# A change to a kernel

A Trainium2 kernel in raw Bass. Each change is traced through the code before it is run; then its result is given, and at the end why.

## The inputs

From the reference program:

~~~python
kernel_name = 'mk_seq_postln_d1_jaxref_r8_02c4b4'
_drawn_inputs = setup_inputs
def setup_inputs(seed: int=0):
    np.random.seed(seed)
    _w = jnp.asarray
    def _L0_attn_setup():
        import jax, jax.numpy as jnp
        import numpy as np
        DIM = 128
        HEADS = 16
        DIM_HEAD = DIM // HEADS
        LATENT = DIM // 4
        SCALE = DIM_HEAD ** (-0.5)
        key = jax.random.key(seed)
        ks = jax.random.split(key, 8)
        B, S = (2, 256)
        init = lambda k, shape, fan_in: jax.random.normal(k, shape, jnp.float32) * fan_in ** (-0.5)
        return {'x': jax.random.normal(ks[0], (B, S, DIM), jnp.float32), 'Wq': init(ks[1], (DIM, DIM), DIM), 'bq': jnp.zeros((DIM,), jnp.float32), 'Wl': init(ks[2], (DIM, LATENT), DIM), 'bl': jnp.zeros((LATENT,), jnp.float32), 'Wk': init(ks[3], (LATENT, DIM), LATENT), 'bk': jnp.zeros((DIM,), jnp.float32), 'Wv': init(ks[4], (LATENT, DIM), LATENT), 'bv': jnp.zeros((DIM,), jnp.float32), 'Wo': init(ks[5], (DIM, DIM), DIM), 'bo': jnp.zeros((DIM,), jnp.float32)}
    _L0_attn_in = _L0_attn_setup()
    def _L0_ffn_setup():
        import jax, jax.numpy as jnp
        import numpy as np
        B, L, H, E, FF, C = (4, 256, 128, 8, 512, 2)
        key = jax.random.key(seed)
        ks = jax.random.split(key, 6)
        s = 0.02
        return {'x': jax.random.normal(ks[0], (B, L, H), dtype=jnp.float32), 'Wg': jax.random.normal(ks[1], (H, E), dtype=jnp.float32) * s, 'W1': jax.random.normal(ks[2], (E, H, FF), dtype=jnp.float32) * s, 'b1': jnp.zeros((E, FF), dtype=jnp.float32), 'W2': jax.random.normal(ks[3], (E, FF, H), dtype=jnp.float32) * s, 'b2': jnp.zeros((E, H), dtype=jnp.float32)}
    _L0_ffn_in = _L0_ffn_setup()
    _d = {'L0_attn_x': _L0_attn_in['x'], 'L0_attn_Wq': _L0_attn_in['Wq'], 'L0_attn_bq': _L0_attn_in['bq'], 'L0_attn_Wl': _L0_attn_in['Wl'], 'L0_attn_bl': _L0_attn_in['bl'], 'L0_attn_Wk': _L0_attn_in['Wk'], 'L0_attn_bk': _L0_attn_in['bk'], 'L0_attn_Wv': _L0_attn_in['Wv'], 'L0_attn_bv': _L0_attn_in['bv'], 'L0_attn_Wo': _L0_attn_in['Wo'], 'L0_attn_bo': _L0_attn_in['bo'], 'L0_ffn_Wg': _L0_ffn_in['Wg'], 'L0_ffn_W1': _L0_ffn_in['W1'], 'L0_ffn_b1': _L0_ffn_in['b1'], 'L0_ffn_W2': _L0_ffn_in['W2'], 'L0_ffn_b2': _L0_ffn_in['b2']}
    _x0 = _d['L0_attn_x']
    _d['L0_attn_x'] = jax.random.normal(jax.random.fold_in(jax.random.key(seed), 1), (16, 256, 128), dtype=_x0.dtype)
    del _x0
    return _d
def setup_inputs(seed=0):
    import zlib
    import numpy as np
    out = dict(_drawn_inputs(seed))
    spreads = {'L0_attn_bq': (0.0, 0.436),
     'L0_attn_bl': (0.0, 0.1),
     'L0_attn_bk': (0.0, 0.8),
     'L0_attn_bv': (0.0, 0.1),
     'L0_attn_bo': (0.0, 0.1),
     'L0_ffn_b1': (0.0, 0.427),
     'L0_ffn_b2': (0.0, 0.1)}
    factors = {}
    for name, (base, spread) in spreads.items():
        noise = np.random.default_rng([zlib.crc32(name.encode()), seed]).standard_normal(out[name].shape)
        drawn = base * np.exp(spread * noise) if base else spread * noise
        out[name] = jnp.asarray(drawn.astype(out[name].dtype))
    for name, factor in factors.items():
        out[name] = (out[name] * factor).astype(out[name].dtype)
    return out
~~~

## The kernel

This version passes the check below. Parts that the changes do not touch are left out, as marked.

~~~python
from contextlib import ExitStack
import concourse.bass as bass
from concourse import mybir
P = 128
ALU = mybir.AluOpType
ACT = mybir.ActivationFunctionType
AX = mybir.AxisListType.X
F32 = mybir.dt.float32
F32R = mybir.dt.float32r
BF16 = mybir.dt.bfloat16
F16 = mybir.dt.float16
I32 = mybir.dt.int32
U32 = mybir.dt.uint32
BATCHES, SEQ, D = 16, 256, 128
HEADS, DH, LATENT = 16, 8, 32
EXPERTS, FF = 8, 512
TOKENS = BATCHES * SEQ
CAPACITY = TOKENS * 2 // EXPERTS
TILES = TOKENS // P
PAIRS = BATCHES // 2
NPART = TILES * EXPERTS
SCALE = DH ** -0.5
EPS = 1e-5
NR = NG = 4
TERMS = 3
GATED = D + EXPERTS
CHUNKS = CAPACITY // P
SEARCH_STEPS = 12
FBLK = FF // P
HOT_PARTS = 8
ID_BASE = TOKENS // 2
PREP_AT = {0: "xT", 1: "q", 2: "latent", 4: "k", 12: "v"}
MAX_AT = {3: "max3", 7: "max0", 9: "max1", 13: "max2"}
TAIL_AT = {5: "norm0", 6: "norm1", 8: "oT", 10: "y", 14: "xcT", 15: "logits"}
BANK = {"xT": 0, "latent": 0, "q": 1, "k": 0, "v": 1, "max3": 1, "max0": 1, "max1": 1, "max2": 0,
        "norm0": 1, "norm1": 0, "oT": 0, "y": 0, "xcT": 1, "logits": 0}
READS = {"latent": "xT", "q": "xT", "k": "latent", "v": "latent", "oT": "norm0", "y": "oT", "logits": "xcT"}
FIRST_BANK = [k % 3 for k in range(HEADS - 1)] + [1]
FIRST_AGO = [next(a for a in range(1, 5) if FIRST_BANK[(k - a) % HEADS] == FIRST_BANK[k]) for k in range(HEADS)]
def half_jobs(prep, this, nxt, tail):
    jobs = {}
    if prep:
        jobs.update(PREP_AT)
    jobs.update({s: j for s, j in MAX_AT.items() if (this if j == "max3" else nxt)})
    if tail:
        jobs.update(TAIL_AT)
    return sorted(jobs.items())
def uses(jobs):
    return [sum(BANK[j] == bank for j in jobs) for bank in range(2)]
PROLOGUE = list(PREP_AT.values()) + ["max0", "max1", "max2"]
FIRST = [half_jobs(True, True, True, False), half_jobs(False, True, True, True)]
MIDDLE = [half_jobs(True, True, True, True), half_jobs(False, True, True, True)]
LAST = [half_jobs(False, True, True, True), half_jobs(False, True, False, True)]
N_FIRST, N_MIDDLE, N_LAST = (uses([j for h in body for _, j in h]) for body in (FIRST, MIDDLE, LAST))
BASE_FIRST = uses(PROLOGUE)
BASE_MIDDLE = [b + n for b, n in zip(BASE_FIRST, N_FIRST)]
BASE_LAST = [b + (PAIRS - 2) * n for b, n in zip(BASE_MIDDLE, N_MIDDLE)]
BASE_END = [b + n for b, n in zip(BASE_LAST, N_LAST)]
def numbers(jobs, base):
    base, out = list(base), {}
    for job in jobs:
        out[job] = base[BANK[job]]
        base[BANK[job]] = base[BANK[job]] + 1
    return out
class Half:
    def __init__(self, n, side, first=False, last=False):
        self.n, self.side, self.b = n, side, 2 * n + side
# ... lines 68 to 74 left out
        before = uses([j for _, j in body[0]]) if side else [0, 0]
        self.side_0 = numbers([j for _, j in body[0]], base)
        self.uses = numbers([j for _, j in body[side]], [b + k for b, k in zip(base, before)])
        self.jobs = dict(body[side])
        self.after = (side + 1) % 2
        self.after_pair = n + side
def passed(engine, waits):
    engine.sem_inc(waits, 1)
def run_pairs(engine, body, last_pairs=1):
    for side in range(2):
        body(Half(0, side, first=True))
    with engine.Fori(1, PAIRS - last_pairs) as n:
        for side in range(2):
            body(Half(n, side))
    for n in range(PAIRS - last_pairs, PAIRS):
        for side in range(2):
            body(Half(n, side, last=(n == PAIRS - 1)))
def post_ln_layer(nc, x, Wq, bq, Wl, bl, Wk, bk, Wv, bv, Wo, bo, Wg, W1, b1, W2, b2, out):
    with ExitStack() as ctx:
        def sb(name, shape, dt=F32):
            return ctx.enter_context(nc.sbuf_tensor(name, shape, dt))
        def psum(name, shape):
            return ctx.enter_context(nc.psum_tensor(name, shape, F32))
        def sem(name):
            return ctx.enter_context(nc.semaphore(name))
        q_split = nc.dram_tensor("q_split", [PAIRS, NR, TERMS, DH, NG, 2, SEQ], F32, kind="Internal").ap()
        k_split = nc.dram_tensor("k_split", [PAIRS, NR, TERMS, DH, NG, 2, SEQ], F32, kind="Internal").ap()
        x1_table = nc.dram_tensor("x1_table", [TOKENS, GATED], F32, kind="Internal").ap()
        summed = nc.dram_tensor("summed", [TOKENS, D], F32, kind="Internal").ap()
        token_list = nc.dram_tensor("token_list", [EXPERTS, CAPACITY], U32, kind="Internal").ap()
        banks = psum("banks", [P, 8, 512])
        ps_first, ps_job = banks[:, 0:3], banks[:, 3:5]
        ps_second = banks[:, 5:7]
        ps_pv = banks[:, 7].rearrange("p (r i) -> p r i", r=2)
        ps_up, ps_turn = banks[:, 0:4], banks[:, 4]
        ps_a = ps_job[:, 0]
        ident = sb("ident", [P, P])
# ... lines 112 to 126 left out
        x_pair, xT = sb("x_pair", [P, 4, D]), sb("xT", [P, 2 * SEQ])
# ... lines 128 to 131 left out
        q_hi, q_lo = sb("q_hi", [P, 2 * SEQ], F32R), sb("q_lo", [P, 2 * SEQ], F32R)
        v_stage = sb("v_stage", [P, 4, D])
        v_ones = sb("v_ones", [P, 2, 2, HEADS, 32])
        q_stack = sb("q_stack", [P, 2, NR, NG, SEQ], F32R)
        k_first = sb("k_first", [P, 2, NG, SEQ], F32R)
        k_second = sb("k_second", [P, 2, NG, SEQ], F32R)
        row_max = sb("row_max", [P, NR, 2 * NG])
        shift_t = sb("shift_t", [2 * NG, NR, P], F32R)
        probs = sb("probs", [P, 8, 2 * SEQ])
        oT_raw = sb("oT_raw", [P, NR, SEQ])
        den = sb("den", [P, 2, HEADS])
        o_nat, oT = sb("o_nat", [P, 2, D]), sb("oT", [P, SEQ])
        resid, xc = sb("resid", [P, 2, D]), sb("xc", [P, 2, D])
        stats, mean_var = sb("stats", [P, 2, 6]), sb("mean_var", [P, 2, 2])
        xcT = sb("xcT", [P, SEQ])
        xc_all = sb("xc_all", [P, TILES, D])
        var_all, rstd = sb("var_all", [P, TILES]), sb("rstd", [P, TILES])
        logits = sb("logits", [P, TILES, EXPERTS])
        late_in = sem("late_in")
        weights_in, consts_set, perm_done = sem("weights_in"), sem("consts_set"), sem("perm_done")
# ... lines 152 to 155 left out
        rows_biased, latent_one, k_kept = sem("rows_biased"), sem("latent_one"), sem("k_kept")
        hi_done, k_cut, q_cut = sem("hi_done"), sem("k_cut"), sem("q_cut")
        split_stored = sem("split_stored")
        q_in = [sem(f"q_in{r}") for r in range(NR)]
        k_first_in = [sem(f"k_first_in{s}") for s in range(2)]
        shift_in = [sem(f"shift_in{r}") for r in range(NR)]
        first_full, first_free = sem("first_full"), sem("first_free")
        second_full, exp_done = sem("second_full"), sem("exp_done")
        v_ready, pv_done, o_copied = sem("v_ready"), sem("pv_done"), sem("o_copied")
        den_done, stats_done, mv_done = sem("den_done"), sem("stats_done"), sem("mv_done")
        pool_waits, act_waits, dve_waits = sem("pool_waits"), sem("act_waits"), sem("dve_waits")
        shift_ones, indices_set, own, own_loop = sem("shift_ones"), sem("indices_set"), sem("own"), sem("own_loop")
        var_kept, centred, xc_kept = sem("var_kept"), sem("centred"), sem("xc_kept")
        lg = sb("lg", [P, TILES, EXPERTS])
        lgT = sb("lgT", [P, 2 * P])
        abs_col, abs_row, bound = sb("abs_col", [P, 1]), sb("abs_row", [1, 1]), sb("bound", [1, 1])
        bound_col = sb("bound_col", [P, 1])
        quarters, widths = sb("quarters", [P, SEARCH_STEPS + 1, 4]), sb("widths", [P, SEARCH_STEPS + 1, 4])
        thr, next_thr = sb("thr", [P, 4]), sb("next_thr", [P, 4])
# ... lines 175 to 222 left out
        block = ctx.enter_context(nc.Block())
        def last_free(engine, job, uses_of):
            number = uses_of[job]
            if not (type(number) is int and number == 0):
                engine.wait_ge(job_free[BANK[job]], number)
        def made(engine, job, uses_of):
            engine.wait_ge(job_full[BANK[job]], uses_of[job] + 1)
        def copied_out(engine, job, uses_of):
            engine.wait_ge(job_free[BANK[job]], uses_of[job] + 1)
# ... lines 232 to 234 left out
        N_WEIGHTS, N_LATE = 8, 5
        QT = TILES // 4
        @block.sync
        def _(sp):
# ... lines 239 to 251 left out
            def store_split(pair):
                for cut, parts, dram in ((q_cut, (q_hi, q_hi, q_lo), q_split), (k_cut, (k_hi, k_lo, k_hi), k_split)):
                    sp.wait_ge(cut, pair + 1)
                    for t, part in enumerate(parts):
                        sp.dma_start(dram[pair, :, t].rearrange("r d g s i -> r (d g s i)"),
                                     part[:].bitcast(F32)).then_inc(split_stored, 16)
            def load_k(pair, side):
                for r in range(NR):
                    sp.dma_start(k_first[32 * r + DH:32 * r + 32, side].rearrange("p g i -> p (g i)").bitcast(F32),
                                 k_split[pair, r, :, :, :, side].rearrange("t d g i -> (t d) g i")
                                 ).then_inc(k_first_in[side], 16)
            def load_x(pair):
                sp.dma_start(x_pair[:], x_tiled[:, bass.ds(4 * pair, 4)]).then_inc(x_pair_in, 16)
            def load_q(pair, side, r):
                sp.dma_start(q_stack[32 * r + DH:32 * r + 32, side, r].rearrange("p g i -> p (g i)").bitcast(F32),
                             q_split[pair, r, :, :, :, side].rearrange("t d g i -> (t d) g i")).then_inc(q_in[r], 16)
            def load_shift(job, uses_of, side):
                r = int(job[3])
                copied_out(sp, job, uses_of)
                sp.dma_start(q_stack[32 * r:32 * r + 1, side, r].rearrange("p g i -> p (g i)").bitcast(F32),
                             shift_t[:, r, :].bitcast(F32)).then_inc(shift_in[r], 16)
            STORES = 16 * 2 * TERMS
# ... lines 274 to 308 left out
            def load_expert(e, side):
                sp.dma_start(w1_buf[:, side], W1[e]).then_inc(w_in[side], 16)
                sp.dma_start(w2_buf[:, side], W2[e].rearrange("(c f) h -> f c h", f=P)).then_inc(w_in[side], 16)
# ... lines 312 to 335 left out
        def _(pool):
            g = nc.gpsimd
            g.memset(ident[:], 0.0).then_inc(hi_done, 1)
            pool.wait_ge(hi_done, 1)
            g.affine_select(out=ident[:], in_=ident[:], compare_op=ALU.not_equal, fill=1.0, base=0,
                            pattern=[[-1, P]], channel_multiplier=1).then_inc(consts_set, 1)
            g.memset(ones[:], 1.0).then_inc(consts_set, 1)
            g.memset(eps_col[:], EPS).then_inc(consts_set, 1)
            g.memset(q_stack[:].bitcast(F32), 0.0).then_inc(consts_set, 1)
            g.memset(k_first[:].bitcast(F32), 0.0).then_inc(consts_set, 1)
            g.memset(v_ones[:], 0.0).then_inc(hi_done, 1)
            pool.wait_ge(hi_done, 2)
            g.memset(v_ones[:, :, :, :, DH:DH + 1], 1.0).then_inc(consts_set, 1)
            def split(uses_of):
                for job, full, hi, lo_, done in (("q", q_full, q_hi, q_lo, q_cut), ("k", k_full, k_hi, k_lo, k_cut)):
                    copied_out(pool, job, uses_of)
                    passed(pool, pool_waits)
                    g.tensor_tensor(lo_[:], full, hi[:].bitcast(F32), ALU.subtract).then_inc(done, 1)
            def copy_v(batch, side):
                passed(pool, pool_waits)
                src = v_stage[:, 2 * side:2 * side + 2].rearrange("p j (h d) -> p j h d", h=HEADS)
                g.tensor_copy(v_ones[:, side, :, :, 0:DH], src).then_inc(v_ready, 1)
            def keep_centred(batch):
                pool.wait_ge(centred, 2 * batch + 2)
                passed(pool, pool_waits)
                g.tensor_copy(xc_all[:, bass.ds(2 * batch, 2)], xc[:]).then_inc(xc_kept, 1)
            g.iota(part_i[:], pattern=[[0, 2]], base=0, channel_multiplier=1).then_inc(indices_set, 1)
            g.iota(col_i[:, 0], pattern=[[0, 16], [1, EXPERTS]], base=0, channel_multiplier=0).then_inc(indices_set, 1)
            g.iota(col_i[:, 1], pattern=[[1, 16], [0, EXPERTS]], base=0, channel_multiplier=0).then_inc(indices_set, 1)
            g.iota(iota32_i[:], pattern=[[1, 32]], base=0, channel_multiplier=0).then_inc(indices_set, 1)
            g.iota(token_i[:], pattern=[[P, TILES]], base=-ID_BASE, channel_multiplier=1).then_inc(indices_set, 1)
# ... lines 367 to 378 left out
            def half(h):
                if h.side == 0:
                    if h.prev:
                        pool.wait_ge(pv_done, 4 * h.b)
                    copy_v(h.b + 1, 1)
                    if h.prep:
                        split(h.uses)
                elif h.ahead:
                    pool.wait_ge(pv_done, 4 * h.b)
                    copied_out(pool, "v", h.side_0)
                    copy_v(h.b + 1, 0)
# ... lines 390 to 393 left out
            for q in range(HOT_PARTS):
                ts = slice(q * TILES // HOT_PARTS, (q + 1) * TILES // HOT_PARTS)
                pool.wait_ge(hot_b_made, q + 1)
                ids = token_id[:, ts].unsqueeze(2).unsqueeze(3).to_broadcast([P, TILES // HOT_PARTS, EXPERTS, 32])
                g.tensor_tensor(hot_b[:, ts], hot_b[:, ts], ids, ALU.mult).then_inc(hot_id_made, 1)
            pool.wait_ge(index_in, 16)
            pool.wait_ge(table_out, 16)
# ... lines 401 to 441 left out
        def _(act):
            s = nc.scalar
            act.wait_ge(weights_in, 16 * N_WEIGHTS)
            act.dma_start(rows[:, :, 0:D], x_tiled).then_inc(rows_in, 16)
            def evacuate(job, uses_of):
                if job not in ("xT", "latent", "k", "q", "v", "oT", "xcT"):
                    return
                made(act, job, uses_of)
                bank = ps_job[:, BANK[job]]
                if job == "xT":
                    ins = s.copy(xT[:], bank)
                elif job == "latent":
                    ins = s.activation(latT[0:LATENT], bank[0:LATENT], ACT.Identity, bias=bl_col[:, 0:1])
                elif job in ("k", "q"):
                    full, hi, col = (k_full, k_hi, bk_col) if job == "k" else (q_full, q_hi, bq_col)
                    s.activation(hi[:], bank, ACT.Identity, bias=col[:, 0:1])
                    ins = s.activation(full, bank, ACT.Identity, bias=col[:, 0:1])
                elif job == "v":
                    ins = s.copy(v_stage[:].rearrange("p a b -> p (a b)"), bank)
                elif job == "oT":
                    ins = s.copy(oT[:], bank[:, 0:SEQ])
                else:
                    ins = s.copy(xcT[:], bank[:, 0:SEQ])
                ins.then_inc(job_free[BANK[job]], 1)
            def keep_k(pair, side):
                act.wait_ge(k_first_in[side], 64 * (pair + 1))
                s.activation(k_second[:, side], k_first[:, side], ACT.Identity,
                             bias=shift_rows[:, 0:1]).then_inc(k_kept, 1)
            act.wait_ge(consts_set, 3)
            s.activation(warm[:], eps_col[:, 0:1], ACT.Exp).then_inc(warmed, 1)
            act.wait_ge(bias_out, 1)
            act.wait_ge(shift_ones, 1 + NR)
            in_prologue = numbers(PROLOGUE, [0, 0])
            for job in PROLOGUE:
                evacuate(job, in_prologue)
            keep_k(0, 0)
            def half(h):
                for k in range(HEADS):
                    r, gg = divmod(k, NG)
                    head = 16 * h.b + k
                    if k in h.jobs:
                        job = h.jobs[k]
                        if job in ("k", "q"):
                            act.wait_ge(k_cut if job == "k" else q_cut, h.n + 1)
                            act.wait_ge(split_stored, 16 * 2 * TERMS * (h.n + 1))
                        if job == "v":
                            act.wait_ge(v_ready, h.b + 2)
                        evacuate(job, h.uses)
                    act.wait_ge(second_full, head + 1)
                    if gg == 0 and (h.prev or r >= 2):
                        act.wait_ge(pv_done, 4 * h.b + r - 1)
                    s.activation(probs[:, 4 * (r % 2) + gg], ps_second[:, k % 2], ACT.Exp,
                                 scale=SCALE).then_inc(exp_done, 1)
                    if k == 5 and h.nxt:
                        keep_k(h.after_pair, h.after)
                    if k == 11:
                        act.wait_ge(pv_done, 4 * h.b + 2)
                        if h.prev:
                            made(act, "norm1", h.uses)
                        s.copy(oT_raw[:, 0:2].rearrange("p r i -> p (r i)"),
                               ps_pv.rearrange("p r i -> p (r i)")).then_inc(o_copied, 1)
            run_pairs(act, half)
            at_end = numbers(TAIL_AT.values(), BASE_END)
            evacuate("oT", at_end)
            evacuate("xcT", at_end)
            act.wait_ge(var_kept, BATCHES)
            s.activation(rstd[:], var_all[:], ACT.Sqrt, bias=eps_col[:, 0:1]).then_inc(var_rooted, 1)
            act.wait_ge(rstd_made, 1)
            act.wait_ge(xc_kept, BATCHES)
            with act.Fori(0, TILES) as t:
                s.activation(rows[:, bass.ds(t, 1), 0:D].rearrange("p o d -> p (o d)"),
                             xc_all[:, bass.ds(t, 1)].rearrange("p o d -> p (o d)"),
                             ACT.Copy, scale=rstd[:, bass.ds(t, 1)]).then_inc(rows_scaled, 1)
            act.wait_ge(lg_made, 1)
            s.activation(rows[:, :, D:GATED], lg[:], ACT.Sigmoid).then_inc(gates_made, 1)
            act.wait_ge(b1_out, 1)
            def gelu(n, blk):
                for f in range(FBLK):
                    act.wait_ge(up_full, 16 * n + 4 * blk + f + 1)
                    if f == 0 and not (type(n) is int and blk < 2):
                        act.wait_ge(down_full, 4 * n + blk - 1)
                    passed(act, act_waits)
                    s.activation(hT[:, blk % 2, f], ps_up[:, f], ACT.Gelu,
                                 bias=b1_cols[:, bass.ds(FBLK * (2 * n + blk // 2) + f, 1)]).then_inc(gelu_done, 1)
# ... lines 526 to 530 left out
            def normalise(q):
                act.wait_ge(f_biased, q + 1)
                for t in range(QT * q, QT * (q + 1)):
                    s.activation(xc_all[:, t], xc_all[:, t], ACT.Identity, scale=f_rstd[:, t:t + 1],
                                 bias=f_bias[:, t:t + 1]).then_inc(f_done, 1)
            for q in range(4):
                act.wait_ge(f_averaged, QT * (q + 1))
                s.activation(f_sd[:, q * QT:(q + 1) * QT].unsqueeze(2), f_mv[:, q * QT:(q + 1) * QT, 1:2], ACT.Sqrt,
                             bias=eps_col[:, 0:1]).then_inc(f_rooted, 1)
# ... lines 540 to 543 left out
        def _(pe):
            t_ = nc.tensor
            pe.wait_ge(weights_in, 16 * N_WEIGHTS)
            pe.wait_ge(consts_set, 2)
            pe.wait_ge(perm_done, 4)
            pe.wait_ge(latent_one, 1)
            for i in range(2):
                mm = t_.matmul(ps_pv[:, 0, i:i + 1], bias_perm[:, i], ones[0:1, 0:1], start=True, stop=True)
            mm.then_inc(bias_made, 1)
            def run_job(job, uses_of, batch, tail_batch=None):
                last_free(pe, job, uses_of)
                if job in READS:
                    copied_out(pe, READS[job], uses_of)
                if job == "oT":
                    copied_out(pe, "norm1", uses_of)
                bank = ps_job[:, BANK[job]]
                if job == "xT":
                    pe.wait_ge(x_pair_in, 16 * (batch + 1))
                    for c in range(4):
                        mm = t_.transpose(bank[:, c * P:(c + 1) * P], x_pair[:, c], ident[:])
                elif job == "latent":
                    mm = t_.matmul(bank[0:LATENT, :], wl[:], xT[:], start=True, stop=True)
                elif job == "k":
                    mm = t_.matmul(bank, wk[:], latT[0:LATENT], start=True, stop=True)
                elif job == "q":
                    mm = t_.matmul(bank, wq[:], xT[:], start=True, stop=True)
                elif job == "v":
                    for c in range(4):
                        o = bank[:, c * D:(c + 1) * D]
                        mm = t_.matmul(o, latT[:, c * P:(c + 1) * P], wv[:], start=True, stop=True)
                elif job.startswith("max"):
                    r = int(job[3])
                    pe.wait_ge(first_free, 16 * batch + 4 * (r + 1))
                    mm = t_.transpose(bank[0:2 * NG, 0:P], row_max[:, r], ident[:])
                elif job.startswith("norm"):
                    i = int(job[4])
                    pe.wait_ge(o_copied, 2 * tail_batch + 2)
                    for r in range(NR):
                        mm = t_.transpose(bank[:, r * P:(r + 1) * P], oT_raw[:, r, i * P:(i + 1) * P], ident[:])
                elif job == "oT":
                    for i in range(2):
                        mm = t_.transpose(bank[:, i * P:(i + 1) * P], o_nat[:, i], ident[:])
                elif job == "y":
                    for i in range(2):
                        o = bank[:, i * D:(i + 1) * D]
                        mm = t_.matmul(o, oT[:, i * P:(i + 1) * P], wo[:], start=True, stop=True)
                elif job == "xcT":
                    pe.wait_ge(centred, 2 * tail_batch + 2)
                    for i in range(2):
                        mm = t_.transpose(bank[:, i * P:(i + 1) * P], xc[:, i], ident[:])
                else:
                    for i in range(2):
                        mm = t_.matmul(bank[:, i * EXPERTS:(i + 1) * EXPERTS], xcT[:, i * P:(i + 1) * P], wg[:],
                                       start=True, stop=True)
                mm.then_inc(job_full[BANK[job]], 1)
            def first_pass(batch, side, pair, k, fresh):
                r, gg = divmod(k, NG)
# ... lines 601 to 605 left out
                    pe.wait_ge(first_free, 16 * batch + k - FIRST_AGO[k] + 1)
                for i in range(2):
                    o = ps_first[:, FIRST_BANK[k], i * SEQ:(i + 1) * SEQ]
                    mm = t_.matmul(o, q_stack[:, side, r, gg, i * P:(i + 1) * P], k_first[:, side, gg],
                                   start=True, stop=True)
                mm.then_inc(first_full, 1)
            def pv(batch, side, r):
                for j in range(2):
                    for gg in range(NG):
                        mm = t_.matmul(ps_pv[32 * gg:32 * gg + 32, r % 2], v_ones[:, side, j, NR * r + gg],
                                       probs[:, 4 * (r % 2) + gg, j * SEQ:(j + 1) * SEQ],
                                       start=(j == 0), stop=(j == 1), tile_position=(0, 32 * gg))
                mm.then_inc(pv_done, 1)
            in_prologue = numbers(PROLOGUE, [0, 0])
            for job in PREP_AT.values():
                run_job(job, in_prologue, 0)
            pe.wait_ge(bias_out, 1)
            for k in range(HEADS):
                if k in MAX_AT and MAX_AT[k] != "max3":
                    run_job(MAX_AT[k], in_prologue, 0)
                first_pass(0, 0, 0, k, True)
            def half(h):
                for k in range(HEADS):
# ... lines 629 to 643 left out
                    if h.prev or k >= 2:
                        pe.wait_ge(exp_done, 16 * h.b + k - 1)
                    for j in range(2):
                        mm = t_.matmul(ps_second[:, k % 2, j * SEQ:(j + 1) * SEQ],
                                       k_second[:, h.side, gg, j * P:(j + 1) * P],
                                       q_stack[:, h.side, r, gg], start=True, stop=True)
                    mm.then_inc(second_full, 1)
                    if k == 2 and h.prev:
                        pe.wait_ge(exp_done, 16 * h.b)
                        pv(h.b - 1, 1 - h.side, 3)
                    if k in (6, 10, 14):
                        group = k // 4 - 1
                        pe.wait_ge(exp_done, 16 * h.b + 4 * (group + 1))
                        if group == 0:
                            pe.wait_ge(v_ready, h.b + 1)
                            if h.prev:
                                pe.wait_ge(o_copied, 2 * h.b)
                        if group == 2:
                            pe.wait_ge(o_copied, 2 * h.b + 1)
                        pv(h.b, h.side, group)
            run_pairs(pe, half)
            pe.wait_ge(exp_done, 16 * BATCHES)
            pv(BATCHES - 1, 1, 3)
            at_end = numbers(TAIL_AT.values(), BASE_END)
            for job in TAIL_AT.values():
                run_job(job, at_end, None, BATCHES - 1)
            dv = [0]
            def dve_step(n=1):
                dv[0] += n
                pe.wait_ge(dve_a, dv[0])
            pe.wait_ge(late_in, 16 * N_LATE)
            t_.transpose(ps_second[:, 0, 0:EXPERTS * FBLK], b1_rows[:],
                         ident[0:EXPERTS * FBLK, 0:EXPERTS * FBLK]).then_inc(pe_a, 1)
            dve_step()
            for i in range(2):
                mm = t_.transpose(ps_a[:, i * P:(i + 1) * P], lg[:, 16 * i:16 * i + 16].rearrange("p t e -> p (t e)"), ident[:])
            mm.then_inc(pe_a, 1)
            dve_step()
            t_.transpose(ps_pv[0:1, 0, 0:P], abs_col[:], ident[:]).then_inc(pe_a, 1)
            dve_step()
            t_.matmul(ps_a[:, 0:1], ones[0:1, :], bound[:], start=True, stop=True).then_inc(pe_a, 1)
            for n in range(SEARCH_STEPS):
                pe.wait_ge(counted, 3 * n + 3)
                t_.matmul(ps_pv[:, 0, 0:3], same_eb[:], counts[:], start=True, stop=True).then_inc(totalled, 1)
            dve_step()
            t_.matmul(ps_a[:, 0:2 * EXPERTS], ones[:], lo_hi[:].rearrange("p a e -> p (a e)"), start=True,
                      stop=True).then_inc(pe_a, 1)
            dve_step()
            t_.matmul(ps_pv[:, 0, 0:EXPERTS], ones_b[:], gt_sum[:], start=True, stop=True).then_inc(pe_a, 1)
            def prefix(mask, which):
                flat = mask[:].rearrange("p t e -> p (t e)")
                for i in range(2):
                    mm = t_.matmul(ps_pv[:, 1, i:i + 1], flat[:, i * P:(i + 1) * P], ones_b[:, 0:1], start=True, stop=True)
                mm.then_inc(pe_a, 1)
                dve_step()
                t_.matmul(ps_a[:, 0:NPART], upper_b[:], flat, start=True, stop=False, skip_group_check=True)
# ... lines 700 to 703 left out
                t_.matmul(ps_a[:, P:2 * P], second, before_b[:], start=False, stop=True,
                          skip_group_check=True).then_inc(pe_a, 1)
            dve_step()
            prefix(tie, 0)
            dve_step()
            prefix(sel, 1)
            for t in range(TILES):
# ... lines 711 to 713 left out
                for q in range(2):
                    mm = t_.matmul(ps_second[:, q, 0:P], hot_a[:, t, 4 * q:4 * q + 4].rearrange("p e s -> p (e s)"),
                                   hot_b[:, t, 4 * q:4 * q + 4].rearrange("p e s -> p (e s)"),
                                   start=(t == 0), stop=(t == TILES - 1))
            mm.then_inc(pe_a, 1)
            def turn(n, blk):
                side, hb = divmod(blk, 2)
                pe.wait_ge(taken_in[blk], 64 * (n + 1))
                if not (type(n) is int and n == 0 and blk == 0):
                    pe.wait_ge(turned_copied, 4 * n + blk)
                for c in range(4):
                    mm = t_.transpose(ps_turn[:, c * P:(c + 1) * P], taken[:, side, 4 * hb + c, 0:D], ident[:])
                mm.then_inc(turned, 1)
            def up(n, blk, fs):
                side = blk // 2
                if fs[0] == 0:
                    if blk % 2 == 0:
                        pe.wait_ge(w_in[side], 32 * (n + 1))
                    pe.wait_ge(turned_copied, 4 * n + blk + 1)
                for f in fs:
                    if not (type(n) is int and n == 0 and blk == 0):
                        pe.wait_ge(gelu_done, 16 * n + 4 * blk + f - 3)
                    t_.matmul(ps_up[:, f], w1_buf[:, side, f * P:(f + 1) * P], takenT[:, blk % 2],
                              start=True, stop=True).then_inc(up_full, 1)
            def down(n, blk, early):
                side = blk // 2
                pe.wait_ge(gelu_done, 16 * n + 4 * blk + 4)
                if not early:
                    pe.wait_ge(y_summed, 4 * n + blk - 1)
                for c in range(4):
                    for f in range(FBLK):
                        mm = t_.matmul(ps_second[:, blk % 2, c * P:(c + 1) * P], hT[:, blk % 2, f, c * P:(c + 1) * P],
                                       w2_buf[:, side, f], start=(f == 0), stop=(f == FBLK - 1))
                mm.then_inc(down_full, 1)
            pe.wait_ge(found, 1)
            def four_blocks(n, begin):
                turn(n, 0)
                if not begin:
                    down(n - 1, 3, False)
                up(n, 0, (0, 1))
                for blk in range(1, 4):
                    turn(n, blk)
                    up(n, blk - 1, (2, 3))
                    up(n, blk, (0,))
                    down(n, blk - 1, begin and blk < 3)
                    up(n, blk, (1,))
                up(n, 3, (2, 3))
# ... lines 761 to 765 left out
        def _(dve):
# ... lines 767 to 771 left out
            for nat, perm in ((wq_nat[:], wq[:]), (wk_nat[:], wk[:]), (bias_rows[:, 0], bias_perm[:, 0]),
                              (bias_rows[:, 1], bias_perm[:, 1])):
                v.tensor_copy(perm.rearrange("p (r d g) -> p r d g", r=NR, g=NG),
                              nat.rearrange("p (r g d) -> p r d g", r=NR, g=NG)).then_inc(perm_done, 1)
            for r in range(NR):
                v.memset(shift_rows[32 * r:32 * r + 1], 1.0).then_inc(shift_ones, 1)
            dve.wait_ge(bias_made, 1)
            v.tensor_copy(bq_col[:], ps_pv[:, 0, 0:1])
            v.tensor_copy(bk_col[:], ps_pv[:, 0, 1:2]).then_inc(bias_out, 1)
            def take_maxima(batch, k):
                r, gg = divmod(k, NG)
                dve.wait_ge(first_full, 16 * batch + k + 1)
                v.tensor_reduce(row_max[:, r, 2 * gg:2 * gg + 2],
                                ps_first[:, FIRST_BANK[k]].rearrange("p (i j) -> p i j", i=2),
                                AX, ALU.max).then_inc(first_free, 1)
            def evacuate(job, uses_of, batch, tail):
                if job in ("xT", "latent", "k", "q", "v", "oT", "xcT"):
                    return
                made(dve, job, uses_of)
                bank = ps_job[:, BANK[job]]
                if job.startswith("max"):
                    r = int(job[3])
                    if not (type(batch) is int and batch == 0):
                        dve.wait_ge(shift_in[r], 16 * batch)
                    ins = v.tensor_scalar(shift_t[:, r], bank[0:2 * NG, 0:P], -1.0, None, ALU.mult)
                elif job.startswith("norm"):
                    i = int(job[4])
                    heads = bank.rearrange("p (h c) -> p h c", c=32)
                    v.reciprocal(den[:, i].unsqueeze(2), heads[:, :, DH:DH + 1]).then_inc(den_done, 1)
                    dve.wait_ge(den_done, 2 * tail + i + 1)
                    ins = v.tensor_tensor(o_nat[:, i].rearrange("p (h d) -> p h d", d=DH), heads[:, :, 0:DH],
                                          den[:, i].unsqueeze(2).to_broadcast([P, HEADS, DH]), ALU.mult)
                elif job == "y":
                    if not (type(tail) is int and tail == 0):
                        dve.wait_ge(centred, 2 * tail)
                    else:
                        dve.wait_ge(rows_biased, 1)
                    ins = v.tensor_tensor(resid[:], bank[:, 0:2 * D].rearrange("p (i d) -> p i d", i=2),
                                          rows[:, bass.ds(2 * tail, 2), 0:D], ALU.add)
                else:
                    ins = v.tensor_copy(logits[:, bass.ds(2 * tail, 2)],
                                        bank[:, 0:2 * EXPERTS].rearrange("p (i e) -> p i e", i=2))
                ins.then_inc(job_free[BANK[job]], 1)
            def finish(stage, uses_of, tail):
                if stage == 0:
                    copied_out(dve, "y", uses_of)
                    for i in range(2):
                        v.bn_stats(stats[:, i], resid[:, i]).then_inc(stats_done, 1)
                elif stage == 1:
                    dve.wait_ge(stats_done, 2 * tail + 2)
                    passed(dve, dve_waits)
                    for i in range(2):
                        v.bn_aggr(mean_var[:, i], stats[:, i]).then_inc(mv_done, 1)
                else:
                    dve.wait_ge(mv_done, 2 * tail + 2)
                    if not (type(tail) is int and tail == 0):
                        dve.wait_ge(xc_kept, tail)
                    for i in range(2):
                        v.tensor_scalar(xc[:, i], resid[:, i], mean_var[:, i, 0:1], None,
                                        ALU.subtract).then_inc(centred, 1)
                    v.tensor_copy(var_all[:, bass.ds(2 * tail, 2)].unsqueeze(2), mean_var[:, :, 1:2]).then_inc(var_kept, 1)
            sent, chained = [0], [0]
            def for_pe(ins):
                sent[0] += 1
                ins.then_inc(dve_a, 1)
                dve.wait_ge(dve_a, sent[0])
            def link(ins):
                chained[0] += 1
                ins.then_inc(own, 1)
                dve.wait_ge(own, chained[0])
            for n in range(SEARCH_STEPS + 1):
# ... lines 843 to 859 left out
            def half(h):
                for k in range(HEADS):
                    if k in h.jobs:
                        job = h.jobs[k]
                        evacuate(job, h.uses, h.b if job == "max3" else h.b + 1, h.b - 1)
                    if h.nxt:
                        take_maxima(h.b + 1, k)
                    if k in (10, 11, 12) and h.prev:
                        finish(k - 10, h.uses, h.b - 1)
                    if k == 3 and h.prev:
                        dve.wait_ge(pv_done, 4 * h.b)
                        v.tensor_copy(oT_raw[:, 2:4], ps_pv).then_inc(o_copied, 1)
            run_pairs(dve, half)
            dve.wait_ge(pv_done, 4 * BATCHES)
            v.tensor_copy(oT_raw[:, 2:4], ps_pv).then_inc(o_copied, 1)
            at_end = numbers(TAIL_AT.values(), BASE_END)
            for job in TAIL_AT.values():
                evacuate(job, at_end, None, BATCHES - 1)
                if job == "y":
                    for stage in range(3):
                        finish(stage, at_end, BATCHES - 1)
            read = [0]
            def from_pe():
                read[0] += 1
                dve.wait_ge(pe_a, read[0])
            dve.wait_ge(var_rooted, 1)
            v.reciprocal(rstd[:], rstd[:]).then_inc(rstd_made, 1)
            dve.wait_ge(rstd_made, 1)
            v.tensor_tensor(lg[:], logits[:], rstd[:].unsqueeze(2).to_broadcast([P, TILES, EXPERTS]),
                            ALU.mult).then_inc(lg_made, 1)
            dve.wait_ge(lg_made, 1)
            for_pe(v.memset(abs_row[:], 0.0))
# ... lines 892 to 956 left out
            def scales(q):
                part = slice(QT * q, QT * (q + 1))
                dve.wait_ge(f_rooted, q + 1)
                v.reciprocal(f_rstd[:, part], f_sd[:, part]).then_inc(f_inverted, 1)
                dve.wait_ge(f_inverted, q + 1)
                v.scalar_tensor_tensor(out=f_bias[:, part].unsqueeze(2), in0=f_mv[:, part, 0:1], scalar=-1.0,
                                       in1=f_rstd[:, part].unsqueeze(2), op0=ALU.mult, op1=ALU.mult).then_inc(f_biased, 1)
            def copy_turned(n, blk):
                dve.wait_ge(turned, 4 * n + blk + 1)
                v.tensor_copy(takenT[:, blk % 2], ps_turn).then_inc(turned_copied, 1)
                if blk % 2:
                    side = blk // 2
                    e = 2 * n + side
                    if not (type(n) is int and n == 0):
                        dve.wait_ge(y_made, 8 * (e - 2) + 8)
                    v.tensor_copy(gates[:, side].unsqueeze(2), taken[:, side, :, bass.ds(D + e, 1)]).then_inc(gates_kept, 1)
# ... lines 973 to 1009 left out
_INS = ['L0_attn_x', 'L0_attn_Wq', 'L0_attn_bq', 'L0_attn_Wl', 'L0_attn_bl', 'L0_attn_Wk', 'L0_attn_bk',
        'L0_attn_Wv', 'L0_attn_bv', 'L0_attn_Wo', 'L0_attn_bo', 'L0_ffn_Wg', 'L0_ffn_W1', 'L0_ffn_b1',
        'L0_ffn_W2', 'L0_ffn_b2']
def kernel(**inputs):
# ... lines 1014 to 1019 left out
    for name in _INS:
        a = _np.ascontiguousarray(inputs[name])
        arrays[f"in_{name}"] = a
        args.append(nc.dram_tensor(f"in_{name}", a.shape, _mybir.dt.from_np(a.dtype), kind="ExternalInput").ap())
    out = nc.dram_tensor("out", (BATCHES, SEQ, D), F32, kind="ExternalOutput").ap()
# ... lines 1025 to 1027 left out
~~~

## The check

Each version is built for the chip and then run in the instruction-level simulator with its race detector on. The run must end, and the outputs must be finite and agree with the reference within bounds. A version can fail by a data race, a semaphore race, a deadlock, NaN or inf, wrong values, a read of memory that it has not written, or a refusal by the build. The simulator fills memory that was never written with NaN and refuses most reads of bytes that still belong to an earlier tile.

## Change 1, to the kernel above

~~~diff
--- before.py
+++ after.py
@@ -30,11 +30,12 @@
 HOT_PARTS = 8
 ID_BASE = TOKENS // 2
 PREP_AT = {0: "xT", 1: "q", 2: "latent", 4: "k", 12: "v"}
-MAX_AT = {3: "max3", 7: "max0", 9: "max1", 13: "max2"}
-TAIL_AT = {5: "norm0", 6: "norm1", 8: "oT", 10: "y", 14: "xcT", 15: "logits"}
-BANK = {"xT": 0, "latent": 0, "q": 1, "k": 0, "v": 1, "max3": 1, "max0": 1, "max1": 1, "max2": 0,
-        "norm0": 1, "norm1": 0, "oT": 0, "y": 0, "xcT": 1, "logits": 0}
-READS = {"latent": "xT", "q": "xT", "k": "latent", "v": "latent", "oT": "norm0", "y": "oT", "logits": "xcT"}
+MAX_AT = {3: "max3", 6: "max0", 9: "max1", 13: "max2"}
+TAIL_AT = {5: "norm", 8: "oT", 10: "y", 14: "xcT", 15: "logits"}
+BANK = {"xT": 0, "q": 1, "latent": 0, "max3": 1, "k": 0, "norm": 1, "max0": 0, "oT": 1, "max1": 0, "y": 1, "v": 0,
+        "max2": 1, "xcT": 0, "logits": 1}
+READS = {"latent": "xT", "q": "xT", "k": "latent", "v": "latent", "oT": "norm", "y": "oT", "logits": "xcT"}
+OFFSET, SLOT = [0, DH + 1, 2 * (DH + 1), 0], [0, 0, 0, 1]
 FIRST_BANK = [k % 3 for k in range(HEADS - 1)] + [1]
 FIRST_AGO = [next(a for a in range(1, 5) if FIRST_BANK[(k - a) % HEADS] == FIRST_BANK[k]) for k in range(HEADS)]
 def half_jobs(prep, this, nxt, tail):
@@ -138,7 +139,7 @@
         row_max = sb("row_max", [P, NR, 2 * NG])
         shift_t = sb("shift_t", [2 * NG, NR, P], F32R)
         probs = sb("probs", [P, 8, 2 * SEQ])
-        oT_raw = sb("oT_raw", [P, NR, SEQ])
+        oT_raw = sb("oT_raw", [P, 2, SEQ])
         den = sb("den", [P, 2, HEADS])
         o_nat, oT = sb("o_nat", [P, 2, D]), sb("oT", [P, SEQ])
         resid, xc = sb("resid", [P, 2, D]), sb("xc", [P, 2, D])
@@ -162,6 +163,7 @@
         first_full, first_free = sem("first_full"), sem("first_free")
         second_full, exp_done = sem("second_full"), sem("exp_done")
         v_ready, pv_done, o_copied = sem("v_ready"), sem("pv_done"), sem("o_copied")
+        o_scaled = sem("o_scaled")
         den_done, stats_done, mv_done = sem("den_done"), sem("stats_done"), sem("mv_done")
         pool_waits, act_waits, dve_waits = sem("pool_waits"), sem("act_waits"), sem("dve_waits")
         shift_ones, indices_set, own, own_loop = sem("shift_ones"), sem("indices_set"), sem("own"), sem("own_loop")
@@ -345,7 +347,10 @@
             g.memset(k_first[:].bitcast(F32), 0.0).then_inc(consts_set, 1)
             g.memset(v_ones[:], 0.0).then_inc(hi_done, 1)
             pool.wait_ge(hi_done, 2)
-            g.memset(v_ones[:, :, :, :, DH:DH + 1], 1.0).then_inc(consts_set, 1)
+            for r in range(NR):
+                at = OFFSET[r] + DH
+                ins = g.memset(v_ones[:, :, :, NG * r:NG * r + NG, at:at + 1], 1.0)
+            ins.then_inc(consts_set, 1)
             def split(uses_of):
                 for job, full, hi, lo_, done in (("q", q_full, q_hi, q_lo, q_cut), ("k", k_full, k_hi, k_lo, k_cut)):
                     copied_out(pool, job, uses_of)
@@ -354,7 +359,9 @@
             def copy_v(batch, side):
                 passed(pool, pool_waits)
                 src = v_stage[:, 2 * side:2 * side + 2].rearrange("p j (h d) -> p j h d", h=HEADS)
-                g.tensor_copy(v_ones[:, side, :, :, 0:DH], src).then_inc(v_ready, 1)
+                for r in range(NR):
+                    heads = slice(NG * r, NG * r + NG)
+                    g.tensor_copy(v_ones[:, side, :, heads, OFFSET[r]:OFFSET[r] + DH], src[:, :, heads]).then_inc(v_ready, 1)
             def keep_centred(batch):
                 pool.wait_ge(centred, 2 * batch + 2)
                 passed(pool, pool_waits)
@@ -485,7 +492,7 @@
                             act.wait_ge(k_cut if job == "k" else q_cut, h.n + 1)
                             act.wait_ge(split_stored, 16 * 2 * TERMS * (h.n + 1))
                         if job == "v":
-                            act.wait_ge(v_ready, h.b + 2)
+                            act.wait_ge(v_ready, NR * (h.b + 2))
                         evacuate(job, h.uses)
                     act.wait_ge(second_full, head + 1)
                     if gg == 0 and (h.prev or r >= 2):
@@ -494,12 +501,11 @@
                                  scale=SCALE).then_inc(exp_done, 1)
                     if k == 5 and h.nxt:
                         keep_k(h.after_pair, h.after)
-                    if k == 11:
-                        act.wait_ge(pv_done, 4 * h.b + 2)
+                    if k == 15:
+                        act.wait_ge(pv_done, 4 * h.b + 3)
                         if h.prev:
-                            made(act, "norm1", h.uses)
-                        s.copy(oT_raw[:, 0:2].rearrange("p r i -> p (r i)"),
-                               ps_pv.rearrange("p r i -> p (r i)")).then_inc(o_copied, 1)
+                            made(act, "norm", h.uses)
+                        s.copy(oT_raw[:, 0], ps_pv[:, 0]).then_inc(o_copied, 1)
             run_pairs(act, half)
             at_end = numbers(TAIL_AT.values(), BASE_END)
             evacuate("oT", at_end)
@@ -554,8 +560,6 @@
                 last_free(pe, job, uses_of)
                 if job in READS:
                     copied_out(pe, READS[job], uses_of)
-                if job == "oT":
-                    copied_out(pe, "norm1", uses_of)
                 bank = ps_job[:, BANK[job]]
                 if job == "xT":
                     pe.wait_ge(x_pair_in, 16 * (batch + 1))
@@ -575,11 +579,12 @@
                     r = int(job[3])
                     pe.wait_ge(first_free, 16 * batch + 4 * (r + 1))
                     mm = t_.transpose(bank[0:2 * NG, 0:P], row_max[:, r], ident[:])
-                elif job.startswith("norm"):
-                    i = int(job[4])
+                elif job == "norm":
                     pe.wait_ge(o_copied, 2 * tail_batch + 2)
-                    for r in range(NR):
-                        mm = t_.transpose(bank[:, r * P:(r + 1) * P], oT_raw[:, r, i * P:(i + 1) * P], ident[:])
+                    for i in range(2):
+                        for slot_ in range(2):
+                            mm = t_.transpose(bank[:, (2 * i + slot_) * P:(2 * i + slot_ + 1) * P],
+                                              oT_raw[:, slot_, i * P:(i + 1) * P], ident[:])
                 elif job == "oT":
                     for i in range(2):
                         mm = t_.transpose(bank[:, i * P:(i + 1) * P], o_nat[:, i], ident[:])
@@ -612,9 +617,10 @@
             def pv(batch, side, r):
                 for j in range(2):
                     for gg in range(NG):
-                        mm = t_.matmul(ps_pv[32 * gg:32 * gg + 32, r % 2], v_ones[:, side, j, NR * r + gg],
+                        mm = t_.matmul(ps_pv[32 * gg:32 * gg + 32, SLOT[r]], v_ones[:, side, j, NR * r + gg],
                                        probs[:, 4 * (r % 2) + gg, j * SEQ:(j + 1) * SEQ],
-                                       start=(j == 0), stop=(j == 1), tile_position=(0, 32 * gg))
+                                       start=(j == 0 and r in (0, 3)), stop=(j == 1 and r in (2, 3)),
+                                       tile_position=(0, 32 * gg), skip_group_check=True)
                 mm.then_inc(pv_done, 1)
             in_prologue = numbers(PROLOGUE, [0, 0])
             for job in PREP_AT.values():
@@ -655,11 +661,9 @@
                         group = k // 4 - 1
                         pe.wait_ge(exp_done, 16 * h.b + 4 * (group + 1))
                         if group == 0:
-                            pe.wait_ge(v_ready, h.b + 1)
+                            pe.wait_ge(v_ready, NR * (h.b + 1))
                             if h.prev:
                                 pe.wait_ge(o_copied, 2 * h.b)
-                        if group == 2:
-                            pe.wait_ge(o_copied, 2 * h.b + 1)
                         pv(h.b, h.side, group)
             run_pairs(pe, half)
             pe.wait_ge(exp_done, 16 * BATCHES)
@@ -794,13 +798,21 @@
                     if not (type(batch) is int and batch == 0):
                         dve.wait_ge(shift_in[r], 16 * batch)
                     ins = v.tensor_scalar(shift_t[:, r], bank[0:2 * NG, 0:P], -1.0, None, ALU.mult)
-                elif job.startswith("norm"):
-                    i = int(job[4])
-                    heads = bank.rearrange("p (h c) -> p h c", c=32)
-                    v.reciprocal(den[:, i].unsqueeze(2), heads[:, :, DH:DH + 1]).then_inc(den_done, 1)
-                    dve.wait_ge(den_done, 2 * tail + i + 1)
-                    ins = v.tensor_tensor(o_nat[:, i].rearrange("p (h d) -> p h d", d=DH), heads[:, :, 0:DH],
-                                          den[:, i].unsqueeze(2).to_broadcast([P, HEADS, DH]), ALU.mult)
+                elif job == "norm":
+                    raw = bank.rearrange("p (i s g c) -> p i s g c", i=2, s=2, g=NG)
+                    dens = den[:].rearrange("p i (r g) -> p i g r", g=NG)
+                    end = OFFSET[2] + DH + 1
+                    v.reciprocal(dens[:, :, :, 0:3], raw[:, :, 0, :, DH:end:DH + 1]).then_inc(den_done, 1)
+                    v.reciprocal(dens[:, :, :, 3:4], raw[:, :, 1, :, DH:DH + 1]).then_inc(den_done, 1)
+                    dve.wait_ge(den_done, 2 * tail + 2)
+                    for i in range(2):
+                        v.tensor_tensor(o_nat[:, i].rearrange("p (r g d) -> p g r d", r=NR, g=NG)[:, :, 0:3],
+                                        raw[:, i, 0, :, 0:end].rearrange("p g (r c) -> p g r c", r=3)[:, :, :, 0:DH],
+                                        dens[:, i, :, 0:3].unsqueeze(3).to_broadcast([P, NG, 3, DH]),
+                                        ALU.mult).then_inc(o_scaled, 1)
+                    ins = v.tensor_tensor(o_nat[:, :, 3 * NG * DH:].rearrange("p i (g d) -> p i g d", g=NG),
+                                          raw[:, :, 1, :, 0:DH],
+                                          den[:, :, 3 * NG:].unsqueeze(3).to_broadcast([P, 2, NG, DH]), ALU.mult)
                 elif job == "y":
                     if not (type(tail) is int and tail == 0):
                         dve.wait_ge(centred, 2 * tail)
@@ -868,10 +880,10 @@
                         finish(k - 10, h.uses, h.b - 1)
                     if k == 3 and h.prev:
                         dve.wait_ge(pv_done, 4 * h.b)
-                        v.tensor_copy(oT_raw[:, 2:4], ps_pv).then_inc(o_copied, 1)
+                        v.tensor_copy(oT_raw[:, 1], ps_pv[:, 1]).then_inc(o_copied, 1)
             run_pairs(dve, half)
             dve.wait_ge(pv_done, 4 * BATCHES)
-            v.tensor_copy(oT_raw[:, 2:4], ps_pv).then_inc(o_copied, 1)
+            v.tensor_copy(oT_raw[:, 1], ps_pv[:, 1]).then_inc(o_copied, 1)
             at_end = numbers(TAIL_AT.values(), BASE_END)
             for job in TAIL_AT.values():
                 evacuate(job, at_end, None, BATCHES - 1)
~~~

### Trace

1. Hunks in order.
- Tables: `max0` moves to slot 6. `norm0` and `norm1` merge into `norm`. `BANK` alternates 0/1 by slot. `OFFSET` = [0, 9, 18, 0] and `SLOT` = [0, 0, 0, 1].
- `oT_raw` shrinks to [P, 2, SEQ], and a semaphore `o_scaled` is added.
- Pool: four memsets of ones columns in `v_ones`; `copy_v` becomes four copies, each incrementing `v_ready`.
- ACT: the `v_ready` wait is scaled by NR. The `ps_pv` copy moves from k == 11 to k == 15, waits for `pv_done` 4b+3 and copies slot 0 only.
- PE: `oT` drops its wait on `norm1`. `norm` does four transposes. `pv` writes `SLOT[r]` with new start/stop flags. The group 2 wait on `o_copied` goes.
- DVE: new `norm` evacuation; slot 1 copies into `oT_raw[:, 1]`.

2. Job banks. By slot the order is xT0, q1, latent0, max3 1, k0, norm1, max0 0, oT1, max1 0, y1, v0, max2 1, xcT0, logits1. `numbers` counts each bank in that order, and `run_job` calls `last_free` before writing. `latent` and `k` share bank 0; `copied_out(pe, READS[job], ...)` orders `k` after the copy of `latent`. `max0` at 6 waits for `first_free` 16*batch+4. DVE has reduced keys 0 to 5 before its own slot 6 job, so four are available. The prologue loop runs `max0` at k = 6 after six first passes, which is also enough. DVE's prologue and the interior of PE's half are left out; the printed parts show no cycle.

3. `v_ones`. Ones columns are at 8, 17, 26 and 8; values occupy 0..7, 9..16, 18..25 and 0..7. All are below 32, and the rest is zero from the first memset, ordered by `hi_done` 2. The copy source `src[:, :, heads]` has shape [P, 2, 4, 8] and so does the destination. `consts_set` still receives one increment there.

4. `v_ready` counts. Each `copy_v` now adds 4. In batch 0, PE waits for 4 before group 0, and ACT waits for 8 before overwriting `v_stage` at job `v`. In batch 14, ACT's number is 64, the total for 16 batches. All increments come from Pool, and each wait is for a complete batch. The counts agree.

5. Do the written-bits survive the new accumulation? Bank 7 holds both slots: 2*256*4 = 2048 bytes. The Trainium skill's PSUM page says a first matmul clears the bits of the whole bank in the quadrants it writes. With r = 0, each gg starts once in its own quadrant, then j = 1 adds. r = 1 and r = 2 add with start False. The start with r = 3 comes at k == 2 of the next half, when slot 0's group is complete, and it clears bits rather than data. The next r = 0 starts afresh at k == 6. Each group lands at rows 32gg+OFFSET[r]+d, and the others add zero there. The sums are right.

6. `norm` layout. Transposes fill `bank[:, (2*i+slot_)*P ...]`, so a row is (i s g c) with c = 32, as `raw` states. `DH:end:DH+1` is 8:27:9, giving 8, 17, 26: three values matching `dens[:, :, :, 0:3]`. Each first multiply has shape [P, 4, 3, 8] on all operands; the last has [P, 2, 4, 8], covering columns 96..127. Each multiply takes one PSUM input, with `den` in SBUF. `den_done` gets two increments per batch and the wait is 2*tail+2. `job_free` sits on the last multiply; it follows the others on DVE's FIFO queue. All 128 columns of each `o_nat[:, i]` are written.

7. `oT_raw` reuse. ACT writes slot 0 at k == 15 of batch b after `made(act, "norm", h.uses)`, so the transposes of batch b-1 are finished. DVE's slot 1 write at k == 3 follows its own evacuation of the previous `norm`. PE's `norm` at 5 waits for `o_copied` 2*tail+2, meaning both copies. No byte is overtaken.

8. ACT copy against `pv` in a middle trip. The copy of `ps_pv[:, 0]` for batch b-1 follows the exp of k = 15. Is the r = 3 matmul, which writes the same bank, held until that copy ends? At k == 2 of batch b, PE has already executed `pe.wait_ge(exp_done, 16 * h.b + k - 1)`, that is 16b+1. That increment belongs to the exp of k = 0 of batch b, queued behind the copy. ACT's queue is strict FIFO, and this exp reads `ps_second` after the copy. For b = 1 the number is 17. The steady trips are therefore ordered by this later exp. Then r = 0 at k == 6 waits for `o_copied` 2b.

9. The last trip. After `run_pairs(pe, half)` PE does `pe.wait_ge(exp_done, 16 * BATCHES)` = 256 and then `pv(BATCHES - 1, 1, 3)`. The 256th increment is the exp of k = 15 of batch 15. ACT issues its copy after that: `if k == 15: act.wait_ge(pv_done, 4 * h.b + 3)` = 63, then `s.copy(oT_raw[:, 0], ps_pv[:, 0])`. Value 63 comes from group 2 at k = 14, before the last second pass, so it is normally met already. No exp follows this copy, so `exp_done` cannot stand for it. No printed line between PE's 256 wait and the r = 3 matmuls waits for `o_copied`.

10. Did the old code hold here? There, the copy sat at k == 11, before the exps of 12 to 15, and the removed `pe.wait_ge(o_copied, 2 * h.b + 1)` also covered it before r = 2. Both guards are absent for batch 15 now.

11. Is touching different columns enough? ACT reads slot 0 and PE writes slot 1, disjoint bytes, but both are in bank 7 and all four quadrants. The PSUM page of the Trainium skill says two engines on one bank and quadrant at once collide, even at disjoint columns, with no hardware arbitration. Both instructions become ready when the exp of k = 15 ends, so the overlap is close to certain.

12. The end on DVE: `dve.wait_ge(pv_done, 4 * BATCHES)` then the slot 1 copy. Nothing orders it with ACT's slot 0 read either; these are two reads of one bank, a second weaker exposure. The final `norm` waits for `o_copied` 32, so the sum is unambiguous and the data itself would be right.

13. Weighing. Layout, counts, accumulation and middle trips close. The fault met first is the batch 15 pair: ACT's copy out of bank 7 against PE's r = 3 group into bank 7, with no wait between them. It should be reported as a PSUM bank conflict. The remaining doubt is whether the detector flags disjoint columns of one bank. The forecast is a data race.

Verdict before the run: it fails with a data race (chance of passing: 27 in 100).

### Result

The version failed with a data race.

~~~text
PsumBankConflict: PSUM bank conflict (core 0): PE WRITE(banks) and the earlier Activation READ(banks) both use PSUM bank 7, partitions 0-31, and nothing orders them: the earlier instruction is Activation instruction #376 and engine PE is only synchronized with Activation instructions through #375.
Prior Instruction I-1604 : ACT TensorCopy wait:S[job_full1]>=97 out=[dt.float32@oT_raw_set:[[512, 128], [1, 256]]] in=[dt.float32@banks_set+3584:[[4096, 128], [1, 256]]]  update:S[o_copied]++1
Current Instruction I-3188 :  PE Matmult wait:S[exp_done]>=256 out=[dt.float32@banks_set+3840:[[4096, 32], [1, 256]]] in=[dt.float32@probs_set+2048:[[4096, 128], [1, 256]], dt.float32@v_ones_set+1408:[[2048, 128], [1, 32]]] start_tensor_calc=True stop_tensor_calc=False tile_size=(128, 32) tile_position=(0, 0) 
~~~

## Trying a fix

Step 9 found this fault: Activation #376 (I-1604) is batch 15's copy out of bank 7, and I-3188 opens the r = 3 group behind `exp_done` 256, which covers Activation only through #375. PE needs `o_copied` 31: 30 from earlier batches plus this copy.

~~~diff
--- before.py
+++ after.py
@@ -668,4 +668,5 @@
             run_pairs(pe, half)
             pe.wait_ge(exp_done, 16 * BATCHES)
+            pe.wait_ge(o_copied, 2 * BATCHES - 1)
             pv(BATCHES - 1, 1, 3)
             at_end = numbers(TAIL_AT.values(), BASE_END)
~~~

The count 31 cannot be reached without ACT's last copy, because DVE's 32nd increment waits for `pv_done` 64, which the guarded group raises. That also orders DVE's final read after ACT's. Earlier batches stay ordered by the next half's first exp. The remaining risk is a second fault in the final `norm` chain or the later phases, which the stopped run never reached; a pass is likely. Chance of passing: 88 in 100.

The patched version passed the check.

The run passed, so the detector accepts the copy and the final r = 3 group as ordered; the layout and counts passed with it, though the patched version was not run on a chip. The patch cures the fault and gives up only the batch 15 overlap that caused it. The forecast's "DVE's 32nd increment" is the semaphore's 32nd and DVE's 16th.

## Why change 1 failed

The deciding rule is that two engines must not use one PSUM bank and quadrant at once, even at disjoint columns. It comes from the Trainium skill's PSUM page, which reports wrong data and a hardware error for overlapping accesses, so a run on a chip can end with that error or with wrong data (not run). In the original kernel the copy stood at `k == 11`, ahead of four exps, and `o_copied` `2 * h.b + 1` was also awaited.

The trace in hindsight. The forecast was right. Step 9 decided it, with 11 supplying the bank rule. Two steps hold a false statement. Step 4 says "In batch 14, ACT's number is 64": `LAST` has no prep, so no `v` job runs there; the last is in batch 12, where the wait is 4 * 14 = 56. Step 12 calls the two reads a "weaker exposure" and says "the data itself would be right"; that follows from the counts only, since the PSUM page reports the error and wrong data for a ScalarE read against a VectorE read too, and wrong data for a reader against a TensorE write. That second exposure is absent in the patched version, since `pv_done` 64 now follows `o_copied` 31. Step 8 is supported: the patched version passed with no wait added in the earlier halves. Step 2 rested partly on left-out lines, as it said.

To carry over. When a PSUM read moves to the last slot of a loop body, check the final trip apart: a wait on another instruction of that engine orders the read only if that instruction is queued after it, and disjoint columns of one bank and quadrant do not excuse a missing order.
